# A change to a kernel

A Trainium2 kernel in Tile. Each change is traced through the code before it is run; then its result is given, and at the end why.

## The inputs

From the reference program:

~~~python
kernel_name = 'mk_conv_seq_d2_conv_nchw256_7e3a4a'
~~~

The reference program's inputs, by name, type and shape:

~~~text
x: float32 [2, 256, 64, 64]
L0_conv_mask: float32 [2, 1, 32, 32]
L0_conv_Wq: float32 [256, 256]
L0_conv_bq: float32 [256]
L0_conv_Wk: float32 [256, 256]
L0_conv_bk: float32 [256]
L0_conv_Wv: float32 [256, 256]
L0_conv_bv: float32 [256]
L0_conv_Wf: float32 [256, 512]
L0_conv_bf: float32 [256]
L1_conv_qkv_w: float32 [256, 768]
L1_conv_qkv_b: float32 [768]
L1_conv_out_w: float32 [256, 256]
L1_conv_out_b: float32 [256]
L1_conv_ca_w1: float32 [256, 64]
L1_conv_ca_b1: float32 [64]
L1_conv_ca_w2: float32 [64, 256]
L1_conv_ca_b2: float32 [256]
L1_conv_sa_w1: float32 [64, 4, 7, 7]
L1_conv_sa_b1: float32 [64]
L1_conv_bn1_g: float32 [64]
L1_conv_bn1_b: float32 [64]
L1_conv_bn1_m: float32 [64]
L1_conv_bn1_v: float32 [64]
L1_conv_sa_w2: float32 [256, 1, 7, 7]
L1_conv_sa_b2: float32 [256]
L1_conv_bn2_g: float32 [256]
L1_conv_bn2_b: float32 [256]
L1_conv_bn2_m: float32 [256]
L1_conv_bn2_v: float32 [256]
~~~

## The kernel

This version passes the check below.

~~~python
import math
from collections import deque
from contextlib import ExitStack
import concourse.bass as bass
import concourse.tile as tile
from concourse import mybir
from concourse.masks import make_identity
from concourse._compat import with_exitstack
F32 = mybir.dt.float32
I32 = mybir.dt.int32
AF = mybir.ActivationFunctionType
ALU = mybir.AluOpType
AX = mybir.AxisListType
PSUM = bass.MemoryType.PSUM
B, C, H, W = 2, 256, 64, 64
N = H * W
P = 128
KC = C // P
CH = 512
NCHUNK = N // CH
HEADS0, HD0 = 8, 32
NPAIR = HEADS0 // 2
HG = 4
NMB = N // P
PB = 4
NPIECE = NMB // PB
AHEAD = 2
HEADS1, HD1 = 4, 64
WS = 8
NW = W // WS
CR = 64
KS, PAD = 7, 3
WP = W + 2 * PAD
RB = 30
BLOCKS = ((0, 0, 24), (17, 24, 40), (34, 40, 64))
NG = C // 4
UG = 8
NU = NG // UG
UW = UG * KS
EPS = 1e-5
SCALE0 = 1.0 / math.sqrt(HD0)
SAFE = 60.0
@with_exitstack
def conv_seq_kernel(ctx: ExitStack, tc: tile.TileContext, a, out):
    nc = tc.nc
    const = ctx.enter_context(tc.tile_pool(name="const", bufs=1))
    dram = ctx.enter_context(tc.tile_pool(name="dram", bufs=1, space=bass.MemoryType.DRAM))
    ps = ctx.enter_context(tc.tile_pool(name="ps", bufs=3, space=PSUM))
    ps1 = ctx.enter_context(tc.tile_pool(name="ps1", bufs=2, space=PSUM))
    def psum2(name):
        return ps.tile([P, 2, CH], F32, tag="s", name=name)
    ident = const.tile([P, P], F32, name="ident")
    make_identity(nc, ident)
    ones = const.tile([P, P], F32, name="ones")
    nc.gpsimd.memset(ones, 1.0)
    headsum = const.tile([P, 32], F32, name="headsum")
    nc.gpsimd.memset(headsum, 0.0)
    for j in range(HG):
        nc.gpsimd.memset(headsum[32 * j : 32 * j + 32, j : j + 1], 1.0)
    def load(name, shape, src, eng, pool=const):
        t = pool.tile(shape, F32, name=name)
        eng.dma_start(t, src)
        return t
    xcs, ycs = [], []
    for u in range(2):
        t = const.tile([P, len(BLOCKS), UG, WP], F32, name=f"xc{u}")
        nc.gpsimd.memset(t, 0.0)
        nc.gpsimd.memset(t[0:1], 1.0)
        xcs.append(t)
        t = const.tile([P, 2, len(BLOCKS), WP], F32, name=f"yc{u}")
        nc.gpsimd.memset(t, 0.0)
        ycs.append(t)
    xo = const.tile([P, KC, WS, WP], F32, name="xo")
    nc.gpsimd.memset(xo, 0.0)
    pbd = []
    for u in range(2):
        t = const.tile([P, 8, P], F32, name=f"pbd{u}")
        nc.gpsimd.memset(t, 0.0)
        pbd.append(t)
    q_s = {
        (b, c): dram.tile([P, KC * CH], F32, name=f"qs_{b}_{c}")
        for b in range(B)
        for c in range(NCHUNK)
    }
    x_s = [dram.tile([H, C, WP], F32, name=f"xs_{b}") for b in range(B)]
    w1_s, w2_s = (dram.tile([NU, P, 32, UW], F32, name=f"w{i}s") for i in (1, 2))
    k_s, v_s = (
        {
            (b, g, p): dram.tile([P, PB * P], F32, name=f"{n}s_{b}_{g}_{p}")
            for b in range(B)
            for g in range(KC)
            for p in range(NPIECE)
        }
        for n in "kv"
    )
    nm = const.tile([P, B * NCHUNK], F32, name="nm")
    flag = const.tile([1, 1], I32, name="flag")
    with (
        tc.tile_pool(name="w0", bufs=1) as w0,
        tc.tile_pool(name="x0", bufs=3) as x0,
        tc.tile_pool(name="st0", bufs=2) as st0,
    ):
        def weight(n):
            return load(n, [P, KC, C], a[n].rearrange("(k p) o -> p k o", p=P), nc.scalar, w0)
        wq, wk, wv = weight("WqT"), weight("WkT"), weight("WvT")
        bias = {}
        for n in ("bq", "bk"):
            t = w0.tile([P, KC], F32, name=n)
            for g in range(KC):
                for j in range(HG):
                    h = HG * g + j
                    nc.scalar.dma_start(
                        t[32 * j : 32 * j + 32, g : g + 1], a[n][h % 2, :, h // 2 : h // 2 + 1]
                    )
            bias[n] = t
        for b in range(B):
            src = a["x"][b].rearrange("(k p) h w -> p k (h w)", p=P)
            for c in range(NCHUNK):
                x = x0.tile([P, KC, CH], F32, tag="x", name=f"x0_{b}_{c}")
                nc.sync.dma_start(x, src[:, :, c * CH : (c + 1) * CH])
                norms = ps1.tile([P, CH], F32, tag="av", name=f"nrm_{b}_{c}")
                for i, (n, w, eng) in enumerate((("q", wq, 0), ("k", wk, 1))):
                    s = psum2(f"{n}0_{b}_{c}")
                    for g in range(KC):
                        for kc in range(KC):
                            rhs = x[:, kc, :]
                            if n == "q":
                                rhs = rhs.rearrange("p (r w c) -> p w r c", r=WS, w=NW)
                            nc.tensor.matmul(
                                s[:, g, :],
                                w[:, kc, g * P : (g + 1) * P],
                                rhs,
                                start=(kc == 0),
                                stop=(kc == KC - 1),
                            )
                    t = st0.tile([P, KC, CH], F32, tag=n, name=f"{n}st_{b}_{c}")
                    sq = st0.tile([P, KC, CH], F32, tag="sq", name=f"{n}sq_{b}_{c}")
                    bt = bias["b" + n]
                    for g in range(KC):
                        nc.vector.tensor_scalar_add(t[:, g, :], s[:, g, :], bt[:, g : g + 1])
                        nc.scalar.activation(
                            sq[:, g, :], s[:, g, :], AF.Square, bias=bt[:, g : g + 1]
                        )
                    for g in range(KC):
                        r = 64 * i + 32 * g
                        nc.tensor.matmul(
                            norms[r : r + 32, :], headsum, sq[:, g, :], start=True, stop=True
                        )
                    if n == "q":
                        nc.sync.dma_start(q_s[b, c], t.rearrange("p g n -> p (g n)"))
                    else:
                        for g in range(KC):
                            nc.sync.dma_start(k_s[b, g, c], t[:, g, :])
                s = psum2(f"v0_{b}_{c}")
                sv = s.rearrange("p a (t o) -> p (a t) o", t=2)
                for m in range(4):
                    for kc in range(KC):
                        nc.tensor.matmul(
                            sv[:, m, :],
                            x[:, kc, m * P : (m + 1) * P],
                            wv[:, kc, :],
                            start=(kc == 0),
                            stop=(kc == KC - 1),
                        )
                v = st0.tile([P, KC, 4, P], F32, tag="v", name=f"vst_{b}_{c}")
                nc.scalar.copy(
                    v.rearrange("p g m d -> p m g d"),
                    sv.rearrange("p m (g d) -> p m g d", g=KC),
                )
                for g in range(KC):
                    nc.sync.dma_start(v_s[b, g, c], v[:, g].rearrange("p m d -> p (m d)"))
                i = b * NCHUNK + c
                nc.vector.tensor_reduce(nm[:, i : i + 1], norms, AX.X, ALU.max)
        top = w0.tile([P, 1], F32, name="top")
        nc.vector.tensor_reduce(top, nm, AX.X, ALU.max)
        row = psum2("toprow")
        nc.tensor.matmul(row[0:1, 0, 0:P], top, ident, start=True, stop=True)
        qk2 = w0.tile([1, 2], F32, name="qk2")
        nc.vector.tensor_reduce(
            qk2, row[0:1, 0, 0:P].rearrange("p (i r) -> p i r", i=2), AX.X, ALU.max
        )
        prod = w0.tile([1, 1], F32, name="prod")
        nc.vector.tensor_mul(prod, qk2[:, 0:1], qk2[:, 1:2])
        nc.vector.tensor_scalar(flag, prod, (SAFE / SCALE0) ** 2, None, ALU.is_le)
    wf = load("WfT", [P, 2 * KC, C], a["WfT"].rearrange("(k p) o -> p k o", p=P), nc.scalar)
    bv = load("bv", [P, KC], a["bv"], nc.scalar)
    bf = load("bf", [P, KC], a["bf"], nc.scalar)
    wqkv = load("qkv_w", [P, KC, 3 * C], a["qkv_w"].rearrange("(k p) o -> p k o", p=P), nc.scalar)
    bqkv = load("qkv_b", [P, 3 * KC], a["qkv_b"], nc.scalar)
    wo = load("out_w", [P, KC, C], a["out_w"].rearrange("(k p) o -> p k o", p=P), nc.scalar)
    bo = load("out_b", [P, KC], a["out_b"], nc.scalar)
    cw1 = load("ca_w1", [P, KC, CR], a["ca_w1"].rearrange("(k p) o -> p k o", p=P), nc.scalar)
    cb1 = load("ca_b1", [CR, 1], a["ca_b1"], nc.scalar)
    cw2 = load("ca_w2", [CR, C], a["ca_w2"], nc.scalar)
    cb2 = load("ca_b2", [P, KC], a["ca_b2"], nc.scalar)
    def batch_norm(name, t):
        g, beta, mean, var, cbias = (t[:, :, i] for i in range(5))
        sc, sh = (cwp.tile(list(g.shape), F32, name=name + i) for i in ("_sc", "_sh"))
        nc.vector.tensor_scalar_add(sc, var, EPS)
        nc.scalar.activation(sc, sc, AF.Sqrt)
        nc.vector.reciprocal(sc, sc)
        nc.vector.tensor_mul(sc, sc, g)
        nc.vector.tensor_sub(sh, cbias, mean)
        nc.vector.tensor_mul(sh, sh, sc)
        nc.vector.tensor_add(sh, sh, beta)
        return sc, sh
    cw = ExitStack()
    below = cw.enter_context(tc.tile_pool(name="below", bufs=1))
    below.tile([P, 25 * 1024], F32, name="room")
    cwp = cw.enter_context(tc.tile_pool(name="cw", bufs=1))
    rows = 32 + 4
    bn1 = cwp.tile([rows, NG, 5], F32, name="bn1")
    nc.gpsimd.dma_start(bn1, a["bn1"].rearrange("g s o -> (g s o)").partition_broadcast(rows))
    sc1, sh1 = batch_norm("bn1", bn1)
    raw1 = cwp.tile([rows, NG, KS], F32, name="raw1")
    m1 = cwp.tile([rows, NG, KS], F32, name="m1")
    nc.gpsimd.memset(m1, 0.0)
    src = a["sa_w1"].rearrange("(h g) k (y x) -> h k y g x", h=2, y=KS)
    for q in range(4):
        nc.gpsimd.dma_start(raw1[KS * q : KS * q + KS], src[q % 2, q // 2])
    nd = 4 * KS
    nc.vector.tensor_mul(
        m1[0:nd], raw1[0:nd], sc1[0:nd].unsqueeze(2).to_broadcast([nd, NG, KS])
    )
    nc.vector.tensor_copy(m1[32:33, :, PAD], sh1[32:33])
    hand = cwp.tile([1, NG, KS], F32, name="hand")
    nc.gpsimd.memset(hand, 0.0)
    nc.gpsimd.memset(hand[:, :, PAD : PAD + 1], 1.0)
    bn2 = cwp.tile([rows, 2, 16, 10], F32, name="bn2")
    nc.gpsimd.memset(bn2, 1.0)
    src = a["bn2"].rearrange("(h q j) s k -> h j q (s k)", h=2, j=4)
    for j in range(4):
        for h in range(2):
            nc.gpsimd.dma_start(
                bn2[KS * j : KS * j + KS, h], src[h, j].partition_broadcast(KS)
            )
            nc.gpsimd.dma_start(bn2[32 + j : 33 + j, h], src[h : h + 1, j])
    sc2, sh2 = batch_norm(
        "bn2", bn2.rearrange("p h q (s k) -> p (h q) s k", k=2)
    )
    raw2 = cwp.tile([rows, 16, 4, KS], F32, name="raw2")
    m2 = cwp.tile([rows, NU, 4, 2, KS], F32, name="m2")
    nc.gpsimd.memset(m2, 0.0)
    src = a["sa_w2"].rearrange("(h q j) k (y x) -> h k j y q x", h=2, j=4, y=KS)
    for i in range(4):
        for j in range(4):
            nc.gpsimd.dma_start(
                raw2[KS * j : KS * j + KS, :, i, :], src[i % 2, i // 2, j]
            )
    for i in range(4):
        h, k = i % 2, i // 2
        v = sc2.rearrange("p (h q) k -> p h q k", h=2)[:, h, :, k]
        nc.vector.tensor_mul(
            m2[0:nd, :, i],
            raw2[0:nd, :, i, :].rearrange("p (u q) x -> p u q x", q=2),
            v[0:nd].rearrange("p (u q) -> p u q", q=2).unsqueeze(3).to_broadcast(
                [nd, NU, 2, KS]
            ),
        )
        v = sh2.rearrange("p (h q) k -> p h q k", h=2)[:, h, :, k]
        nc.vector.tensor_copy(
            m2[32:36, :, i, :, PAD], v[32:36].rearrange("p (u q) -> p u q", q=2)
        )
    zero = cwp.tile([P, 32 * UW], F32, name="zero")
    nc.gpsimd.memset(zero, 0.0)
    for u in range(NU):
        for d in (w1_s, w2_s):
            nc.gpsimd.dma_start(d[u].rearrange("p m f -> p (m f)"), zero)
    r1_s = dram.tile([rows, NU, UW], F32, name="r1s")
    nc.gpsimd.dma_start(
        r1_s.rearrange("p u f -> p (u f)"), m1.rearrange("p g x -> p (g x)")
    )
    r2_s = dram.tile([rows, NU, UW], F32, name="r2s")
    nc.gpsimd.dma_start(
        r2_s.rearrange("p u f -> p (u f)"), m2.rearrange("p u i q x -> p (u i q x)")
    )
    h_s = dram.tile([1, NU, UW], F32, name="hs")
    nc.gpsimd.dma_start(
        h_s.rearrange("p u f -> p (u f)"), hand.rearrange("p g x -> p (g x)")
    )
    def spread(row, n):
        return row.rearrange("p u f -> u p f").to_broadcast([NU, n, UW])
    for d, m, sr, sq in ((w1_s, r1_s, 4, 1), (w2_s, r2_s, 1, 32)):
        band = d.rearrange("u p m f -> u (p m) f")
        for q in range(4):
            for dy in range(KS):
                r0, r1 = max(0, dy - PAD), min(RB, RB + dy - PAD)
                at0 = (sr * (1 + r0) + sq * q) * 32 + 1 + r0 - dy + PAD
                step = 32 * sr + 1
                nc.gpsimd.dma_start(
                    band[:, at0 : at0 + step * (r1 - r0 - 1) + 1 : step, :],
                    spread(m[KS * q + dy : KS * q + dy + 1], r1 - r0),
                )
            if d is w2_s or q == 0:
                at0 = 32 * sq * q
                nc.gpsimd.dma_start(
                    band[:, at0 + 1 : at0 + 1 + RB, :], spread(m[32 + q : 33 + q], RB)
                )
        if d is w1_s:
            nc.gpsimd.dma_start(band[:, 0:1, :], spread(h_s, 1))
    cw.close()
    nc.vector.tensor_scalar_mul(cb2, cb2, 0.5)
    s = psum2("bvf")
    for oc in range(KC):
        for kc in range(KC):
            nc.tensor.matmul(
                s[:, oc, 0:1],
                wf[:, KC + kc, oc * P : (oc + 1) * P],
                bv[:, kc : kc + 1],
                start=(kc == 0),
                stop=(kc == KC - 1),
            )
        nc.vector.tensor_add(bf[:, oc : oc + 1], s[:, oc, 0:1], bf[:, oc : oc + 1])
    for kc in range(KC):
        d = wf[:, kc, kc * P : (kc + 1) * P]
        nc.vector.tensor_sub(d, d, ident)
    def pipeline(arm, shifted, pools):
        kvp, qp, ep, fp, xpool, gp, wp, cp, wsp = pools
        slots = [
            (b, c, g, m)
            for b in range(B)
            for c in range(NCHUNK)
            for g in range(KC)
            for m in range(NMB)
        ]
        kts, vts, qts, xts, fts, mts = {}, {}, {}, {}, {}, {}
        es, acc, first = {}, {}, {}
        now = [0]
        later = deque()
        stages = deque()
        convs = deque()
        ahead = []
        def at(delay, action):
            later.append((now[0] + delay, action))
        def load_piece(n):
            if n * PB >= len(slots):
                return
            b, c, g, m = slots[n * PB]
            p = m // PB
            nm_ = f"{arm}_{b}_{c}_{g}_{p}"
            k = kvp.tile([P, PB * P], F32, tag="k", name=f"k{nm_}")
            nc.sync.dma_start(k, k_s[b, g, p])
            v = kvp.tile([P, PB, P], F32, tag="v", name=f"v{nm_}")
            nc.sync.dma_start(v, v_s[b, g, p].rearrange("p (m d) -> p m d", m=PB))
            kts[b, c, g, p], vts[b, c, g, p] = k, v
        def load_q(b, c):
            q = qp.tile([P, KC, CH], F32, tag="q", name=f"q{arm}_{b}_{c}")
            nc.sync.dma_start(q, q_s[b, c].rearrange("p (g n) -> p g n", g=KC))
            qts[b, c] = q
        def load_x(b, c):
            x = xpool.tile([P, KC, CH], F32, tag="x", name=f"x{arm}_{b}_{c}")
            src = a["x"][b].rearrange("(k p) h w -> p k (h w)", p=P)
            nc.sync.dma_start(x, src[:, :, c * CH : (c + 1) * CH])
            xts[b, c] = x
        def load_mask(b):
            h2 = H // 2
            mp = gp.tile([P, h2 + 2, h2 + 2], F32, tag="mp", name=f"mp{arm}_{b}")
            nc.sync.dma_start(mp[:, 1 : h2 + 1, 1 : h2 + 1], a["mask"][b].partition_broadcast(P))
            nc.gpsimd.tensor_copy(mp[:, 1 : h2 + 1, 0:1], mp[:, 1 : h2 + 1, 1:2])
            nc.gpsimd.tensor_copy(
                mp[:, 1 : h2 + 1, h2 + 1 : h2 + 2], mp[:, 1 : h2 + 1, h2 : h2 + 1]
            )
            nc.gpsimd.tensor_copy(mp[:, 0:1, :], mp[:, 1:2, :])
            nc.gpsimd.tensor_copy(mp[:, h2 + 1 : h2 + 2, :], mp[:, h2 : h2 + 1, :])
            mts[b] = mp
        def row_max(b, c, g):
            q = qts[b, c]
            mx = gp.tile([P, 4, HG, NCHUNK], F32, tag="mx", name=f"mx{arm}_{b}_{c}_{g}")
            for p in range(NPIECE):
                k = kvp.tile([P, PB * P], F32, tag="k", name=f"kx{arm}_{b}_{c}_{g}_{p}")
                nc.sync.dma_start(k, k_s[b, g, p])
                for nb in range(4):
                    for hh in range(2):
                        s = psum2(f"s1{arm}_{b}_{c}_{g}_{nb}_{p}_{hh}")
                        for h in range(2):
                            j = 2 * hh + h
                            r = slice(32 * j, 32 * j + 32)
                            nc.tensor.matmul(
                                s[:, h, :],
                                q[r, g, nb * P : (nb + 1) * P],
                                k[r, :],
                                start=True,
                                stop=True,
                            )
                        nc.vector.tensor_reduce(
                            mx[:, nb, 2 * hh : 2 * hh + 2, p], s, AX.X, ALU.max
                        )
            neg = gp.tile([P, 4, HG], F32, tag="neg", name=f"neg{arm}_{b}_{c}_{g}")
            nc.vector.tensor_reduce(neg, mx, AX.X, ALU.max, negate=True)
            rows = gp.tile([P, CH], F32, tag="rows", name=f"rows{arm}_{b}_{c}_{g}")
            for j in range(HG):
                s = psum2(f"sh{arm}_{b}_{c}_{g}_{j}")
                r = slice(32 * j, 32 * j + 1)
                for nb in range(4):
                    nc.tensor.matmul(
                        s[r, 0, nb * P : (nb + 1) * P],
                        neg[:, nb, j : j + 1],
                        ident,
                        start=True,
                        stop=True,
                    )
                nc.vector.tensor_copy(rows[r, :], s[r, 0, :])
            return rows
        shift = [None]
        def scores(i):
            b, c, g, m = slots[i]
            if shifted and m == 0:
                shift[0] = row_max(b, c, g)
            k, q = kts[b, c, g, m // PB], qts[b, c]
            cols = slice((m % PB) * P, (m % PB + 1) * P)
            tiles = [psum2(f"s{arm}_{i}_{hh}") for hh in range(2)]
            for j in range(HG):
                r = slice(32 * j, 32 * j + 32)
                o = tiles[j // 2][:, j % 2, :]
                nc.tensor.matmul(o, k[r, cols], q[r, g, :], start=True, stop=not shifted)
            if shifted:
                for j in range(HG):
                    r = slice(32 * j, 32 * j + 1)
                    o = tiles[j // 2][:, j % 2, :]
                    nc.tensor.matmul(o, ones[r, :], shift[0][r, :], start=False, stop=True)
            e = ep.tile([P, HG, CH], F32, tag="e", name=f"e{arm}_{i}")
            for hh in range(2):
                nc.scalar.activation(e[:, 2 * hh : 2 * hh + 2, :], tiles[hh], AF.Exp, scale=SCALE0)
            es[i] = e
        def products(i):
            b, c, g, m = slots[i]
            if m == 0:
                acc[0] = ps1.tile([P, CH], F32, tag="av", name=f"av{arm}_{i}")
                acc[1] = ep.tile([P, HG, CH], F32, tag="sum", name=f"sum{arm}_{i}", bufs=2)
            av, total = acc[0], acc[1]
            e, v = es[i], vts[b, c, g, m // PB]
            start, stop = m == 0, m == NMB - 1
            for j in range(HG):
                r = slice(32 * j, 32 * j + 32)
                nc.tensor.matmul(av[r, :], v[:, m % PB, r], e[:, j, :], start=start, stop=stop)
            if m > 0:
                nc.vector.tensor_add(total, first[0] if m == 1 else total, e)
            e = es.pop(i)
            if start:
                first[0] = e
            if stop:
                if g == 0:
                    fts[b, c] = fp.tile([P, KC, CH], F32, tag="f", name=f"f{arm}_{b}_{c}")
                f = fts[b, c]
                nc.scalar.copy(f[:, g, :], av)
                rd = fp.tile([P, CH], F32, tag="rd", name=f"rd{arm}_{i}")
                def denominators():
                    s = psum2(f"dn{arm}_{i}")
                    for j in range(HG):
                        r = slice(32 * j, 32 * j + 32)
                        nc.tensor.matmul(
                            s[r, 0, :], ones[:, 0:32], total[:, j, :], start=True, stop=True
                        )
                    nc.scalar.copy(rd, s[:, 0, :])
                def divide():
                    nc.vector.reciprocal(rd, rd)
                    nc.vector.tensor_mul(f[:, g, :], f[:, g, :], rd)
                at(2, denominators)
                at(3, divide)
        def mask(b, c):
            mp = mts[b]
            i0 = 4 * c + 1
            v = gp.tile([P, WS, H // 2 + 2], F32, tag="mv", name=f"mv{arm}_{b}_{c}")
            t = gp.tile([P, 2, WS, H // 2 + 2], F32, tag="mt", name=f"mt{arm}_{b}_{c}")
            t0 = t[:, 0, 0:4, :]
            nc.vector.tensor_scalar_mul(t0, mp[:, i0 : i0 + 4, :], 0.75)
            for o in range(2):
                nc.vector.scalar_tensor_tensor(
                    v[:, o : o + 7 : 2, :],
                    mp[:, i0 - 1 + 2 * o : i0 + 3 + 2 * o, :],
                    0.25,
                    t0,
                    ALU.mult,
                    ALU.add,
                )
            nc.vector.tensor_scalar_mul(t[:, 0], v, 0.75)
            nc.vector.tensor_scalar_mul(t[:, 1], v, 0.25)
            mc = gp.tile([P, CH], F32, tag="mc", name=f"mc{arm}_{b}_{c}")
            mw = mc.rearrange("p (w r c two) -> p two w r c", w=NW, r=WS, two=2)
            t4 = t.rearrange("p q r c -> p q c r")
            for o in range(2):
                for w in range(NW):
                    cc = slice(4 * w + 1, 4 * w + 5)
                    cn = slice(4 * w + 2 * o, 4 * w + 2 * o + 4)
                    nc.vector.tensor_add(
                        mw[:, o, w], t[:, 0, :, cc], t[:, 1, :, cn]
                    )
            return mc
        def stage(b, c):
            x, f = xts.pop((b, c)), fts.pop((b, c))
            if (b, c) == (B - 1, NCHUNK - 1):
                assert not convs
                ahead.append(convolve(b, conv_after[b, c]))
                next(ahead[0])
            tag = f"{arm}_{b}_{c}"
            mc = mask(b, c)
            yield
            s = psum2(f"hy{tag}")
            t = gp.tile([P, KC, CH], F32, tag="t", name=f"t{tag}")
            x1 = gp.tile([P, KC, CH], F32, tag="x1", name=f"x1{tag}")
            xw = [x[:, kc, :].rearrange("p (r w c) -> p w r c", r=WS, w=NW) for kc in range(KC)]
            for oc in range(KC):
                for kc in range(2 * KC):
                    nc.tensor.matmul(
                        s[:, oc, :],
                        wf[:, kc, oc * P : (oc + 1) * P],
                        xw[kc] if kc < KC else f[:, kc - KC, :],
                        start=(kc == 0),
                        stop=(kc == 2 * KC - 1),
                    )
            for oc in range(KC):
                nc.vector.scalar_tensor_tensor(
                    t[:, oc, :], s[:, oc, :], bf[:, oc : oc + 1], mc, ALU.add, ALU.mult
                )
                win = "p (w r c) -> p w r c"
                nc.vector.tensor_add(
                    x1[:, oc, :].rearrange(win, w=NW, r=WS),
                    t[:, oc, :].rearrange(win, w=NW, r=WS),
                    xw[oc],
                )
            nxt = (b, c + 1) if c + 1 < NCHUNK else (b + 1, 0)
            if nxt[0] < B:
                load_x(*nxt)
            yield
            s = psum2(f"ca1{tag}")
            for kc in range(KC):
                nc.tensor.matmul(
                    s[0:CR, 0, :], cw1[:, kc, :], x1[:, kc, :], start=(kc == 0), stop=(kc == KC - 1)
                )
            gt = gp.tile([CR, CH], F32, tag="g", name=f"g{tag}")
            nc.scalar.activation(gt, s[0:CR, 0, :], AF.Relu, bias=cb1)
            yield
            s = psum2(f"ca2{tag}")
            for oc in range(KC):
                nc.tensor.matmul(
                    s[:, oc, :], cw2[:, oc * P : (oc + 1) * P], gt, start=True, stop=True
                )
            t = gp.tile([P, KC, CH], F32, tag="t", name=f"sg{tag}")
            for oc in range(KC):
                nc.scalar.activation(
                    t[:, oc, :], s[:, oc, :], AF.Tanh, bias=cb2[:, oc : oc + 1], scale=0.5
                )
            nc.scalar.activation(t, t, AF.Copy, bias=0.5, scale=0.5)
            u = wp.tile([P, KC, CH], F32, tag="u", name=f"u{tag}")
            nc.vector.tensor_mul(u, x1, t)
            yield
            qk = wp.tile([P, 4, CH], F32, tag="qk", name=f"qk{tag}")
            for h in range(2):
                s = psum2(f"qk{tag}_{h}")
                for j in range(KC):
                    o = (2 * h + j) * P
                    for kc in range(KC):
                        nc.tensor.matmul(
                            s[:, j, :],
                            wqkv[:, kc, o : o + P],
                            u[:, kc, :],
                            start=(kc == 0),
                            stop=(kc == KC - 1),
                        )
                    n = 2 * h + j
                    nc.scalar.activation(
                        qk[:, n, :], s[:, j, :], AF.Identity, bias=bqkv[:, n : n + 1]
                    )
                yield
            v = wp.tile([P, 4, C], F32, tag="vw", name=f"vw{tag}")
            s = psum2(f"vw{tag}")
            sv = s.rearrange("p a (t o) -> p (a t) o", t=2)
            for t in range(4):
                for kc in range(KC):
                    nc.tensor.matmul(
                        sv[:, t, :],
                        u[:, kc, t * P : (t + 1) * P],
                        wqkv[:, kc, 2 * C : 3 * C],
                        start=(kc == 0),
                        stop=(kc == KC - 1),
                    )
            nc.scalar.copy(v, sv)
            yield
            s = psum2(f"sc{tag}")
            for hc in range(2):
                for t in range(4):
                    for w in range(2):
                        for h in range(2):
                            r = slice(64 * h, 64 * h + 64)
                            blk = 2 * t + hc
                            tok = slice(t * P + 64 * w, t * P + 64 * w + 64)
                            nc.tensor.matmul(
                                s[64 * w : 64 * w + 64, h, 64 * blk : 64 * blk + 64],
                                qk[r, hc, tok],
                                qk[r, 2 + hc, tok],
                                start=True,
                                stop=True,
                            )
            sb = s.rearrange("p u (n k) -> p (u n) k", k=64)
            mx = gp.tile([P, 16], F32, tag="mxw", name=f"mxw{tag}")
            nc.vector.tensor_reduce(mx, sb, AX.X, ALU.max)
            e = wp.tile([P, 16, 64], F32, tag="ew", name=f"ew{tag}")
            nc.vector.tensor_sub(e, sb, mx.unsqueeze(2).to_broadcast([P, 16, 64]))
            nc.scalar.activation(e, e, AF.Exp, scale=HD1**-0.5)
            yield
            rs = gp.tile([P, 16], F32, tag="rsw", name=f"rsw{tag}")
            nc.vector.tensor_reduce(rs, e, AX.X, ALU.add)
            nc.vector.reciprocal(rs, rs)
            for h in range(2):
                for w in range(2):
                    r = slice(64 * w, 64 * w + 64)
                    nc.vector.tensor_mul(
                        pbd[h][r, :, r],
                        e[r, 8 * h : 8 * h + 8, :],
                        rs[r, 8 * h : 8 * h + 8].unsqueeze(2).to_broadcast([64, 8, 64]),
                    )
            yield
            pt = wp.tile([P, 2, 8, P], F32, tag="qk", name=f"pt{tag}")
            for h in range(2):
                s = psum2(f"pt{tag}_{h}")
                st = s.rearrange("p a (n q) -> p (a n) q", q=P)
                for n in range(8):
                    nc.tensor.transpose(st[:, n, :], pbd[h][:, n, :], ident)
                nc.scalar.copy(pt[:, h], st)
                yield
            o = psum2(f"o{tag}")
            for hc in range(2):
                for t in range(4):
                    for h in range(2):
                        n = 2 * hc + h
                        nc.tensor.matmul(
                            o[64 * h : 64 * h + 64, hc, t * P : (t + 1) * P],
                            v[:, t, n * HD1 : (n + 1) * HD1],
                            pt[:, h, 2 * t + hc, :],
                            start=True,
                            stop=True,
                        )
            ot = wp.tile([P, KC, CH], F32, tag="ew", name=f"ot{tag}")
            for kc in range(KC):
                nc.scalar.activation(
                    ot[:, kc, :], o[:, kc, :], AF.Identity, bias=bqkv[:, 4 + kc : 5 + kc]
                )
            yield
            s = psum2(f"op{tag}")
            y = gp.tile([P, KC, CH], F32, tag="t", name=f"y{tag}")
            for oc in range(KC):
                for kc in range(KC):
                    nc.tensor.matmul(
                        s[:, oc, :],
                        wo[:, kc, oc * P : (oc + 1) * P],
                        ot[:, kc, :],
                        start=(kc == 0),
                        stop=(kc == KC - 1),
                    )
                nc.scalar.activation(y[:, oc, :], s[:, oc, :], AF.Identity, bias=bo[:, oc : oc + 1])
            yield
            for oc in range(KC):
                nc.vector.tensor_add(
                    xo[:, oc, :, PAD : PAD + W].rearrange("p r (w c) -> p w r c", c=WS),
                    y[:, oc, :].rearrange("p (w r c) -> p w r c", w=NW, r=WS),
                    u[:, oc, :].rearrange("p (w r c) -> p w r c", w=NW, r=WS),
                )
                nc.gpsimd.dma_start(
                    x_s[b][WS * c : WS * c + WS, oc * P : (oc + 1) * P, :].rearrange(
                        "r p w -> p r w"
                    ),
                    xo[:, oc],
                )
            if (b, c) in conv_after:
                convs.append(ahead.pop(0) if ahead else convolve(b, conv_after[b, c]))
        conv_after = {(b, NCHUNK - 1): (0, 1, 2) for b in range(B - 1)}
        conv_after[B - 1, 5] = (0, 1)
        conv_after[B - 1, NCHUNK - 1] = (2,)
        def convolve(b, blocks):
            nb = len(blocks)
            xs, w1s, w2s, ys = {}, {}, {}, {}
            dst = out[b].rearrange("(g i) r w -> i r g w", i=4)
            tag = f"{arm}_{b}_{blocks[0]}"
            def load_w(u):
                for ws, d, i in ((w1s, w1_s, 1), (w2s, w2_s, 2)):
                    t = wsp.tile([P, 32, UW], F32, tag="w", name=f"w{i}{tag}_{u}")
                    nc.sync.dma_start(t, d[u])
                    ws[u] = t
            def load_x(u):
                x = xs[u] = xcs[u % 2]
                for n, blk in enumerate(blocks):
                    r = BLOCKS[blk][0]
                    for q in range(4):
                        gs = slice(NG * q + UG * u, NG * q + UG * u + UG)
                        nc.sync.dma_start(x[4 + q : 4 + 4 * RB : 4, n], x_s[b][r : r + RB, gs, :])
            def conv1(u):
                if u >= NU:
                    return
                x, w = xs[u], w1s.pop(u).rearrange("p m (g d) -> p g d m", g=UG)
                s = psum2(f"c1{tag}_{u}")
                for q in range(2):
                    for d in range(KS):
                        for j in range(4):
                            nc.tensor.matmul(
                                s[32 * j : 32 * j + 32, q, 0 : nb * W],
                                w[:, 4 * q + j, d, :],
                                x[:, 0:nb, 4 * q + j, d : d + W],
                                start=(d == 0),
                                stop=(d == KS - 1),
                            )
                y = ys[u] = ycs[u % 2]
                nc.scalar.activation(
                    y[:, :, 0:nb, PAD : PAD + W],
                    s[:, :, 0 : nb * W].rearrange("p q (n x) -> p q n x", n=nb),
                    AF.Relu,
                )
            def conv2(u):
                y, w = ys.pop(u), w2s.pop(u).rearrange("p m (i q d) -> p q d (m i)", q=2, i=4)
                tiles = [psum2(f"c2{tag}_{u}_{hh}") for hh in range(2)]
                for q in range(2):
                    for d in range(KS):
                        for j in range(4):
                            r = slice(32 * j, 32 * j + 32)
                            nc.tensor.matmul(
                                tiles[j // 2][:, j % 2, q * nb * W : (q + 1) * nb * W],
                                w[r, q, d],
                                y[r, q, 0:nb, d : d + W],
                                start=(d == 0),
                                stop=(d == KS - 1),
                            )
                z = cp.tile([P, 2, 4, len(BLOCKS) * W], F32, tag="z", name=f"z{tag}_{u}")
                z = z[:, :, :, 0 : nb * W]
                for hh in range(2):
                    nc.scalar.activation(
                        z[:, :, 2 * hh : 2 * hh + 2, :],
                        tiles[hh][:, :, 0 : 2 * nb * W].rearrange("p j (q f) -> p q j f", q=2),
                        AF.Tanh,
                        scale=0.5,
                    )
                nc.scalar.activation(z, z, AF.Copy, bias=0.5, scale=0.5)
                return z
            def gate(u, z):
                x = xs.pop(u)
                z = z.rearrange("p q j (n x) -> p (q j) n x", n=nb)
                nc.vector.tensor_mul(
                    z, z, x[:, 0:nb, :, PAD : PAD + W].rearrange("p n g x -> p g n x")
                )
                for n, blk in enumerate(blocks):
                    x0, r0, r1 = BLOCKS[blk]
                    for i in range(4):
                        p0, p1 = (4 * (r + 1 - x0) + i for r in (r0, r1))
                        nc.gpsimd.dma_start(
                            dst[i, r0:r1, UG * u : UG * u + UG, :], z[p0 : p1 - 3 : 4, :, n, :]
                        )
            load_w(0)
            load_w(1)
            yield
            load_x(0)
            load_x(1)
            yield
            conv1(0)
            yield
            for u in range(NU):
                conv1(u + 1)
                yield
                z = conv2(u)
                yield
                gate(u, z)
                if u + 2 < NU:
                    load_w(u + 2)
                    load_x(u + 2)
                yield
        def run_convs():
            if convs and next(convs[0], convs) is convs:
                convs.popleft()
        def run_later():
            for _ in range(len(later)):
                due, action = later.popleft()
                if due <= now[0]:
                    action()
                else:
                    later.append((due, action))
        def run_stages():
            while stages:
                if next(stages[0], stages) is not stages:
                    return
                stages.popleft()
        load_q(0, 0)
        for n in range(AHEAD):
            load_piece(n)
        load_x(0, 0)
        load_mask(0)
        scores(0)
        for i, (b, c, g, m) in enumerate(slots):
            now[0] = i
            if m % PB == 0:
                load_piece(i // PB + AHEAD)
            if g == KC - 1 and m == 0:
                nxt = (b, c + 1) if c + 1 < NCHUNK else (b + 1, 0)
                if nxt[0] < B:
                    load_q(*nxt)
            if i + 1 < len(slots):
                scores(i + 1)
            products(i)
            if g == KC - 1 and m == NMB - 1:
                at(4, lambda b=b, c=c: stages.append(stage(b, c)))
                if c == NCHUNK - 1 and b + 1 < B:
                    at(32, lambda b=b: load_mask(b + 1))
            run_later()
            if i % 4 == 0:
                run_stages()
            if i % 4 == 2 or (i % 4 == 0 and (b, c) >= (B - 1, 6)):
                run_convs()
        while stages or convs or later:
            now[0] += 1
            run_later()
            run_stages()
            run_convs()
    def arm(name, shifted):
        with (
            tc.tile_pool(name=f"kv{name}", bufs=AHEAD + 1) as kvp,
            tc.tile_pool(name=f"q{name}", bufs=2) as qp,
            tc.tile_pool(name=f"e{name}", bufs=4) as ep,
            tc.tile_pool(name=f"f{name}", bufs=1) as fp,
            tc.tile_pool(name=f"x{name}", bufs=1) as xpool,
            tc.tile_pool(name=f"g{name}", bufs=1) as gp,
            tc.tile_pool(name=f"w{name}", bufs=1) as wp,
            tc.tile_pool(name=f"c{name}", bufs=2) as cp,
            tc.tile_pool(name=f"ws{name}", bufs=4) as wsp,
            tc.manual_schedule(),
        ):
            pipeline(name, shifted, (kvp, qp, ep, fp, xpool, gp, wp, cp, wsp))
    safe = nc.values_load(flag[0:1, 0:1], min_val=0, max_val=1)
    with tc.If(safe > 0) as cond:
        arm("a", False)
    with cond.Else():
        arm("b", True)
def _layout(inputs):
    import numpy as np
    t = {k: np.asarray(v) for k, v in inputs.items()}
    l0 = {k[len("L0_conv_") :]: v for k, v in t.items() if k.startswith("L0_conv_")}
    l1 = {k[len("L1_conv_") :]: v for k, v in t.items() if k.startswith("L1_conv_")}
    def cols(v):
        return v.reshape(-1, P).T
    def pairs(v):
        return v.reshape(NPAIR, 2, HD0).transpose(1, 2, 0)
    def shuffled(v):
        v = v.reshape((CR, 2, 2) + v.shape[1:])
        return np.moveaxis(v, (2, 0, 1), (0, 1, 2)).reshape((P, 2) + v.shape[3:])
    bn1 = np.stack([l1[n] for n in ("bn1_g", "bn1_b", "bn1_m", "bn1_v", "sa_b1")], 1)
    bn2 = np.stack([shuffled(l1[n]) for n in ("bn2_g", "bn2_b", "bn2_m", "bn2_v", "sa_b2")], 1)
    arrays = {
        "x": t["x"],
        "mask": l0["mask"][:, 0],
        "WqT": l0["Wq"].T,
        "WkT": l0["Wk"].T,
        "WvT": l0["Wv"].T,
        "WfT": l0["Wf"].T,
        "bq": pairs(l0["bq"]),
        "bk": pairs(l0["bk"]),
        "bv": cols(l0["bv"]),
        "bf": cols(l0["bf"]),
        "qkv_w": l1["qkv_w"],
        "qkv_b": cols(l1["qkv_b"]),
        "out_w": l1["out_w"],
        "out_b": cols(l1["out_b"]),
        "ca_w1": l1["ca_w1"],
        "ca_b1": l1["ca_b1"][:, None],
        "ca_w2": l1["ca_w2"],
        "ca_b2": cols(l1["ca_b2"]),
        "sa_w1": shuffled(l1["sa_w1"].reshape(C, KS * KS)),
        "sa_w2": shuffled(l1["sa_w2"].reshape(C, KS * KS)),
        "bn1": bn1[:, :, None],
        "bn2": bn2,
    }
    return {k: np.ascontiguousarray(v) for k, v in arrays.items()}
def kernel(**inputs):
    import concourse.bacc as bacc
    from concourse.bass_utils import run_bass_kernel_spmd
    arrays = _layout(inputs)
    nc = bacc.Bacc("TRN2", target_bir_lowering=False, num_devices=1)
    aps = {
        k: nc.dram_tensor(f"in_{k}_dram", v.shape, mybir.dt.from_np(v.dtype), kind="ExternalInput").ap()
        for k, v in arrays.items()
    }
    out = nc.dram_tensor("out_0_dram", (B, C, H, W), F32, kind="ExternalOutput").ap()
    with tile.TileContext(nc) as tc:
        conv_seq_kernel(tc, aps, out)
    r = run_bass_kernel_spmd(nc, [{f"in_{k}_dram": v for k, v in arrays.items()}], core_ids=[0])
    return r.results[0]["out_0_dram"]
~~~

## The check

Each version is built for the chip and then run in the instruction-level simulator with its race detector on. The run must end, and the outputs must be finite and agree with the reference within bounds. A version can fail by a data race, a semaphore race, a deadlock, NaN or inf, wrong values, a read of memory that it has not written, or a refusal by the build. The simulator fills memory that was never written with NaN and refuses most reads of bytes that still belong to an earlier tile. Tile gives a tile its slot at its first write; tiles of one tag take their slots in the order in which the code first writes them, while other ready work may be reordered; a deadlock over slots is found when the kernel is built. The race detector takes semaphore waits and drains, with what follows from them, as order. Queue order serves between TensorE's matmuls and transposes, except in the row-tile case below; on another engine it does not order a compute instruction's write after an earlier compute instruction's read, whatever the distance. It also counts as data races, when nothing orders them, two engines on one PSUM bank and 32-partition quadrant, reads included; two matmuls from different row tiles of one tiling mode into one bank and quadrant; and two Pool instructions in which different Q7 cores both read or both write the same 16 partitions, the cores being counted from each operand's start partition. A wait on an engine's compute instruction covers its earlier compute instructions. Most reads of SBUF or PSUM bytes last written under another tensor's name are refused, padding included.

## Change 1, to the kernel above

~~~diff
--- before.py
+++ after.py
@@ -118,8 +118,8 @@
             for c in range(NCHUNK):
                 x = x0.tile([P, KC, CH], F32, tag="x", name=f"x0_{b}_{c}")
                 nc.sync.dma_start(x, src[:, :, c * CH : (c + 1) * CH])
-                norms = ps1.tile([P, CH], F32, tag="av", name=f"nrm_{b}_{c}")
-                for i, (n, w, eng) in enumerate((("q", wq, 0), ("k", wk, 1))):
+                sqs = []
+                for n, w in (("q", wq), ("k", wk)):
                     s = psum2(f"{n}0_{b}_{c}")
                     for g in range(KC):
                         for kc in range(KC):
@@ -134,18 +134,14 @@
                                 stop=(kc == KC - 1),
                             )
                     t = st0.tile([P, KC, CH], F32, tag=n, name=f"{n}st_{b}_{c}")
-                    sq = st0.tile([P, KC, CH], F32, tag="sq", name=f"{n}sq_{b}_{c}")
+                    sq = st0.tile([P, KC, CH], F32, tag="sq", name=f"{n}sq_{b}_{c}", bufs=4)
                     bt = bias["b" + n]
                     for g in range(KC):
                         nc.vector.tensor_scalar_add(t[:, g, :], s[:, g, :], bt[:, g : g + 1])
                         nc.scalar.activation(
                             sq[:, g, :], s[:, g, :], AF.Square, bias=bt[:, g : g + 1]
                         )
-                    for g in range(KC):
-                        r = 64 * i + 32 * g
-                        nc.tensor.matmul(
-                            norms[r : r + 32, :], headsum, sq[:, g, :], start=True, stop=True
-                        )
+                    sqs += [sq[:, g, :] for g in range(KC)]
                     if n == "q":
                         nc.sync.dma_start(q_s[b, c], t.rearrange("p g n -> p (g n)"))
                     else:
@@ -162,6 +158,11 @@
                             start=(kc == 0),
                             stop=(kc == KC - 1),
                         )
+                norms = ps1.tile([P, CH], F32, tag="av", name=f"nrm_{b}_{c}")
+                for i, sq in enumerate(sqs):
+                    nc.tensor.matmul(
+                        norms[32 * i : 32 * i + 32, :], headsum, sq, start=True, stop=True
+                    )
                 v = st0.tile([P, KC, 4, P], F32, tag="v", name=f"vst_{b}_{c}")
                 nc.scalar.copy(
                     v.rearrange("p g m d -> p m g d"),
@@ -190,8 +191,11 @@
     wo = load("out_w", [P, KC, C], a["out_w"].rearrange("(k p) o -> p k o", p=P), nc.scalar)
     bo = load("out_b", [P, KC], a["out_b"], nc.scalar)
     cw1 = load("ca_w1", [P, KC, CR], a["ca_w1"].rearrange("(k p) o -> p k o", p=P), nc.scalar)
-    cb1 = load("ca_b1", [CR, 1], a["ca_b1"], nc.scalar)
-    cw2 = load("ca_w2", [CR, C], a["ca_w2"], nc.scalar)
+    cb1 = const.tile([P, 1], F32, name="ca_b1")
+    cw2 = const.tile([P, C], F32, name="ca_w2")
+    for h in range(2):
+        nc.scalar.dma_start(cb1[64 * h : 64 * h + 64], a["ca_b1"])
+        nc.scalar.dma_start(cw2[64 * h : 64 * h + 64], a["ca_w2"])
     cb2 = load("ca_b2", [P, KC], a["ca_b2"], nc.scalar)
     def batch_norm(name, t):
         g, beta, mean, var, cbias = (t[:, :, i] for i in range(5))
@@ -522,23 +526,40 @@
             if nxt[0] < B:
                 load_x(*nxt)
             yield
+            half = CH // 2
+            toks = [slice(half * h, half * h + half) for h in range(2)]
             s = psum2(f"ca1{tag}")
             for kc in range(KC):
-                nc.tensor.matmul(
-                    s[0:CR, 0, :], cw1[:, kc, :], x1[:, kc, :], start=(kc == 0), stop=(kc == KC - 1)
-                )
-            gt = gp.tile([CR, CH], F32, tag="g", name=f"g{tag}")
-            nc.scalar.activation(gt, s[0:CR, 0, :], AF.Relu, bias=cb1)
+                for h in range(2):
+                    nc.tensor.matmul(
+                        s[64 * h : 64 * h + 64, 0, 0:half],
+                        cw1[:, kc, :],
+                        x1[:, kc, toks[h]],
+                        start=(kc == 0),
+                        stop=(kc == KC - 1),
+                    )
+            gt = gp.tile([P, half], F32, tag="g", name=f"g{tag}")
+            nc.scalar.activation(gt, s[:, 0, 0:half], AF.Relu, bias=cb1)
             yield
             s = psum2(f"ca2{tag}")
             for oc in range(KC):
-                nc.tensor.matmul(
-                    s[:, oc, :], cw2[:, oc * P : (oc + 1) * P], gt, start=True, stop=True
-                )
+                for h in range(2):
+                    r = slice(64 * h, 64 * h + 64)
+                    nc.tensor.matmul(
+                        s[:, h, half * oc : half * oc + half],
+                        cw2[r, oc * P : (oc + 1) * P],
+                        gt[r, :],
+                        start=True,
+                        stop=True,
+                    )
             t = gp.tile([P, KC, CH], F32, tag="t", name=f"sg{tag}")
             for oc in range(KC):
                 nc.scalar.activation(
-                    t[:, oc, :], s[:, oc, :], AF.Tanh, bias=cb2[:, oc : oc + 1], scale=0.5
+                    t[:, oc, :].rearrange("p (h n) -> p h n", h=2),
+                    s[:, :, half * oc : half * oc + half],
+                    AF.Tanh,
+                    bias=cb2[:, oc : oc + 1],
+                    scale=0.5,
                 )
             nc.scalar.activation(t, t, AF.Copy, bias=0.5, scale=0.5)
             u = wp.tile([P, KC, CH], F32, tag="u", name=f"u{tag}")
~~~

### Trace

**Step 1. The hunks in order.**
- Hunk 1: `norms` (pool `ps1`, tag "av") leaves the loop head and `sqs = []` is added.
- Hunk 2: tag "sq" in `st0` gets `bufs=4`. The norm matmuls are removed and the views `sq[:, g, :]` are collected.
- Hunk 3: `norms` and four matmuls into `norms[32 * i : 32 * i + 32, :]` are placed after the v matmuls.
- Hunk 4: `cb1` becomes [128, 1] and `cw2` [128, 256]. Each is loaded twice, at partitions 0 and 64.
- Hunk 5: ca1 is split by token halves onto PSUM partitions 0-63 and 64-127. `gt` becomes [128, 256]. ca2 uses operands starting at partitions 0 and 64. The Tanh read is re-indexed.

**Step 2. Norm indices.** Old rows: `r = 64 * i + 32 * g`, giving q g0 → 0, q g1 → 32, k g0 → 64, k g1 → 96. New `sqs` order: q g0, q g1, k g0, k g1, so i = 0..3 gives rows 0, 32, 64, 96. The `qk2` split `(i r)` with i=2 still sees q on rows 0-63 and k on rows 64-127.

Each matmul has `start=True, stop=True` on its own quadrant of one bank. The name `i` is reused, but `i = b * NCHUNK + c` is reassigned before `nm[:, i : i + 1]`. Trip (0,0) writes column 0, (0,7) column 7, (1,7) column 15. Rebinding `sq` in the new loop is harmless, since the next trip creates it afresh.

**Step 3. Slots in phase 0.** Can the later release of `sq` starve a tag? Each trip holds two "sq" tiles until the norm matmuls, and four slots exist, so two trips fit. The norm matmuls need only the Square activations of their own trip, plus an "av" slot. That slot is freed by `tensor_reduce(nm..., norms, ...)` two trips back.

Tag "s" has three tiles per trip (q, k, v) in three slots. The q tile is released by its add and Square, the v tile by `nc.scalar.copy(v..., sv...)`. None of these waits on the `norms` of its own trip, so no cycle forms. The `bufs=` keyword on `tile()` is the form already used by `tag="sum", ..., bufs=2`.

**Step 4. Space.** "sq" is 2·512·4 = 4096 bytes per partition, so `st0` grows by 8 KiB. Phase 0 holds roughly:
- `x0`: 12 KiB
- `st0`: q 8 + k 8 + v 8 + sq 16 = 40 KiB
- `w0`: about 6 KiB
- `const`: under 50 KiB (xcs 13.1, ycs 3.3, xo 4.4, pbd 8, weights about 14, small tiles)

That is far below 208 KiB. `cw2` keeps 1 KiB per partition and `cb1` 4 bytes. In the arms, `gt` shrinks from 2048 to 1024 bytes per partition. PSUM pools are unchanged at 3·2 + 2·1 = 8 banks.

**Step 5. Constant loads.** `a["ca_b1"]` is [64, 1] and matches `cb1[0:64]` and `cb1[64:128]`. `a["ca_w2"]` is [64, 256] and matches each half of `cw2`. The two DMAs per tile write disjoint partitions, and together cover all 128 partitions before `bias=cb1` and `cw2[r, ...]` read them. Both tiles are ordinary pool tiles, so Tile supplies the waits for their readers.

**Step 6. ca1 accumulation.** All four matmuls write bank 0 of `s`, columns 0:256. Issue order:
- kc0 h0: partitions 0-63, start
- kc0 h1: partitions 64-127, start
- kc1 h0: accumulate, stop
- kc1 h1: accumulate, stop

Does the second start clear the first group's written-bits? The Trainium skill, "PSUM — Partial Sum Buffer", says a first matmul clears the bank only on the quadrants it writes, and that groups in different quadrants are independent. Its warning concerns groups sharing a quadrant. Here h0 owns quadrants 0-1 and h1 owns quadrants 2-3, so kc1 h0 finds its bits set and adds.

Both matmuls contract over 128 partitions from partition 0, so they are column tiles of the same row tile. `cw1[:, kc, :]` is [128, 64] and the moving operand is [128, 256].

**Step 7. `gt`.** The Relu reads `s[:, 0, 0:half]`, exactly the 128 × 256 region written. Columns 256:512 and bank 1 are unwritten and unread. Partition 64h + j holds hidden unit j for token 256h + n, and `cb1[64h + j]` is bias j. `gt` is written in full under its own name.

**Step 8. ca2 row tiles.** h=0 uses `cw2[0:64]` and `gt[0:64]`. h=1 uses `cw2[64:128]` and `gt[64:128]`. Both operands of each matmul start at the same partition, 0 or 64, which the Trainium skill, "TensorE: Matmul & The Clock Gate", lists as legal tile positions. The outputs span all 128 partitions. Do two row tiles meet in one bank? `psum2` is [128, 2, 512] fp32, so index h is one 2 KiB bank:
- oc0 h0: bank 0, columns 0:256
- oc0 h1: bank 1, columns 0:256
- oc1 h0: bank 0, columns 256:512
- oc1 h1: bank 1, columns 256:512

The index `s[:, h, ...]` gives row tile 0 bank 0 alone and row tile 64 bank 1 alone. The oc1 start clears bits over the bank but leaves oc0's data, and nothing accumulates afterwards.

On slot reuse, the earlier tile in these banks is released only after its evacuating reader, which waited on that tile's matmuls. A later tile in the slot likewise waits for the Tanh reads.

**Step 9. The Tanh reads against TensorE.** For oc=0, ScalarE reads columns 0:256 of both banks, while the oc=1 matmuls write columns 256:512 of those same banks. Different addresses in one bank and quadrant still collide. All four matmuls stand in the code before the first activation, and Tile tracks overlap by bank between engines within one tensor. The oc=0 read therefore waits for oc1 h1 as well. In the code order the matmuls come first, the activations after. Both reads are on ScalarE alone.

**Step 10. Values.** `s[:, :, half*oc : half*oc + half]` is [128, h, 256], holding output channel 128·oc + p for token 256h + n. The destination `t[:, oc, :]` viewed as `p (h n)` puts it at token 256h + n, matching `toks[h]` on `x1`. The bias `cb2[:, oc]` is per channel. Over oc = 0, 1, `t` is fully written before the Copy activation and `tensor_mul(u, x1, t)`. The number of `yield`s and `psum2` calls in `stage` is unchanged, so the interleaving with `scores`, from stage (0,0) through (1,7), keeps its slot pattern.

**Step 11. Weighing.** No index, slot, space or unwritten-read fault was found. The riskiest new access is the pair of row tiles in ca2, closed by `s[:, h, half * oc : half * oc + half]`, which gives each its own bank. Next is the oc=0 Tanh read, ordered by bank-level tracking behind matmuls written earlier. The interleaved ca1 groups are closed by `s[64 * h : 64 * h + 64, ...]`. The version is expected to pass.

Verdict before the run: it passes the check (chance of passing: 88 in 100).

### Result

The version passed the check. It also gave the right result on a Trainium2 chip.

## Why change 1 passed

A near version failed with a data race:

~~~text
PsumBankConflict: PSUM bank conflict (core 0): PE WRITE(ca2a_0_0_2531) and the earlier PE WRITE(ca2a_0_0_2531) both use PSUM bank 3, partitions 0-31, and nothing orders them: the earlier instruction is PE instruction #999 and engine PE is only synchronized with PE instructions through #985. PSUM collision: two Tensor Engine matmuls from different row tiles (stationary operands at SBUF partitions 64 and 0, tiling mode 64x128) write the same PSUM bank quadrant (partitions 0-127 and 0-127) without ordering. The PE array runs different row tiles of one tiling mode concurrently; on trn2 this is NRT error 1004 (PSUM_COLLISION) at 4 or more fp32 columns per matmul and silently wrong sums at 1-2 col [cut]
~~~

From that version to this one:

~~~diff
--- before.py
+++ after.py
@@ -543,17 +543,22 @@
             yield
             s = psum2(f"ca2{tag}")
-            for oc, h in ((0, 0), (1, 1), (1, 0), (0, 1)):
-                r = slice(64 * h, 64 * h + 64)
-                nc.tensor.matmul(
-                    s[:, oc, toks[h]],
-                    cw2[r, oc * P : (oc + 1) * P],
-                    gt[r, :],
-                    start=True,
-                    stop=True,
-                )
+            for oc in range(KC):
+                for h in range(2):
+                    r = slice(64 * h, 64 * h + 64)
+                    nc.tensor.matmul(
+                        s[:, h, half * oc : half * oc + half],
+                        cw2[r, oc * P : (oc + 1) * P],
+                        gt[r, :],
+                        start=True,
+                        stop=True,
+                    )
             t = gp.tile([P, KC, CH], F32, tag="t", name=f"sg{tag}")
             for oc in range(KC):
                 nc.scalar.activation(
-                    t[:, oc, :], s[:, oc, :], AF.Tanh, bias=cb2[:, oc : oc + 1], scale=0.5
+                    t[:, oc, :].rearrange("p (h n) -> p h n", h=2),
+                    s[:, :, half * oc : half * oc + half],
+                    AF.Tanh,
+                    bias=cb2[:, oc : oc + 1],
+                    scale=0.5,
                 )
             nc.scalar.activation(t, t, AF.Copy, bias=0.5, scale=0.5)
~~~

The weak point is ca2. With `gt` split by token halves, the ca2 matmuls contract over 64 partitions starting at 0 or at 64, so they are two row tiles. The Trainium skill, "PSUM — Partial Sum Buffer", states the deciding rule: different row tiles may not access one PSUM bank at the same time, and software must order them. The near version's message says the same. Queue order on TensorE does not cover this pair.

`s[:, h, half * oc : half * oc + half]` keeps it right. `psum2` is [128, 2, 512] fp32, so the middle index selects a 2 KiB bank. Indexing it by `h` gives each row tile its own bank, and `oc` only picks 256 columns inside it. The Tanh read with `rearrange("p (h n) -> p h n", h=2)` restores token order.

The near version wrote `s[:, oc, toks[h]]`, so each bank took both row tiles on partitions 0-127. Its order `((0, 0), (1, 1), (1, 0), (0, 1))` adds no wait. The message reports stationary operands at partitions 64 and 0 for two writes of `ca2a_0_0_2531` into PSUM bank 3. The pair is likely (1, 1) and (1, 0), the first two to share a bank. At 256 columns per matmul, message and page both give error 1004; that version on a chip: not run.

The trace in hindsight. Step 8 decided it: it listed the four ca2 matmuls by bank and column, showed that `s[:, h, ...]` keeps the row tiles at 0 and 64 apart, and step 11 ranked this the riskiest access. The sizes in step 4 and the rows in step 2 recount correctly. Step 9 rested on Tile's bank-level tracking, whose code is not printed; the race detector's pass settles that the Tanh reads were ordered after the matmuls. Step 3 accepted `bufs=4` because the passing code uses that form; the build settles it. The chip run confirms the values from the interleaved ca1 groups of step 6.

To carry over. When a change splits a matmul onto operands that start at different partitions (here 0 and 64), list the PSUM bank and quadrants each matmul writes. Check that no bank and quadrant receives two row tiles of one tiling mode without a wait or an explicit drain, since reordering the matmuls does not order them.
